# A change to a kernel

A Trainium2 kernel in raw Bass. Each change is traced through the code before it is run; then its result is given, and at the end why.

## The inputs

From the reference program:

~~~python
kernel_name = 'mk_gnn_preln_d1_gnn_r64_d9b134'
~~~

The reference program's inputs, by name, type and shape:

~~~text
x: float32 [50000, 256]
src: int32 [12500]
dst: int32 [12500]
edge_weight: float32 [12500]
node_vec: float32 [50000]
L0_gnn_gat_w: float32 [256, 256]
L0_gnn_gat_a_src: float32 [4, 64]
L0_gnn_gat_a_tgt: float32 [4, 64]
L0_gnn_gat_b: float32 [256]
L0_gnn_ln_local_g: float32 [256]
L0_gnn_ln_local_b: float32 [256]
L0_gnn_ln_global_g: float32 [256]
L0_gnn_ln_global_b: float32 [256]
L0_gnn_ln2_g: float32 [256]
L0_gnn_ln2_b: float32 [256]
L0_gnn_in_proj_w: float32 [512, 256]
L0_gnn_conv_w: float32 [256, 4]
L0_gnn_conv_b: float32 [256]
L0_gnn_x_proj_w: float32 [48, 256]
L0_gnn_dt_proj_w: float32 [256, 16]
L0_gnn_dt_proj_b: float32 [256]
L0_gnn_A_log: float32 [256, 16]
L0_gnn_D_param: float32 [256]
L0_gnn_out_proj_w: float32 [256, 256]
L0_gnn_wl: float32 [256, 256]
L0_gnn_wg: float32 [256, 256]
L0_gnn_ff1_w: float32 [512, 256]
L0_gnn_ff1_b: float32 [512]
L0_gnn_ff2_w: float32 [256, 512]
L0_gnn_ff2_b: float32 [256]
~~~

## The kernel

This version passes the check below. Parts that the changes do not touch are left out, as marked.

~~~python
from contextlib import ExitStack
import concourse.bass as bass
from concourse import mybir
ALU = mybir.AluOpType
ACT = mybir.ActivationFunctionType
AX_X = mybir.AxisListType.X
F32 = mybir.dt.float32
BF16 = mybir.dt.bfloat16
I32 = mybir.dt.int32
RMAX = bass.bass_isa.ReduceOp.max
P = 128
D = 256
HALVES = D // P
NH, FOUT = 4, 64
AW = D + NH
NS = 16
RANK = 16
TAPS = 4
CH = 512
SUB = CH // P
PLACES = P * CH
FF = 2 * D
EPS = 1e-5
BIG = 3.4028234e38
FAR = -3.0e38
LN_MAX = 1e18
AHEAD = 3
class Steps:
    def __init__(self, sem, names):
        self.sem, self.names = sem, names.split()
        self.place = {name: i + 1 for i, name in enumerate(self.names)}
    def start(self, eng):
        eng.sem_inc(self.sem, AHEAD * len(self.names))
    def at(self, c, name):
        return (c + AHEAD) * len(self.names) + self.place[name]
    def wait(self, eng, c, name):
        eng.wait_ge(self.sem, self.at(c, name))
    def done(self, ins, name):
        assert name in self.place
        ins.then_inc(self.sem, 1)
def build(nc, a, out):
    N = a["x"].shape[0]
    E = a["src"].shape[0]
    NC = -(-N // CH)
    ET = -(-E // P)
    ET += ET % 2
    NPAD = -(-(N + P) // P) * P
    assert N < PLACES and NC >= 5 and (NC - 2) % 3 == 0
    agg = nc.dram_tensor("agg_table", (NPAD, AW), F32, kind="Internal").ap()
    with ExitStack() as ctx:
        ctx.enter_context(nc.allow_non_contiguous_dma(reason="vectors by channel, a few hundred words each"))
        def sb(name, shape, dt=F32, c=ctx):
            return c.enter_context(nc.sbuf_tensor(name, shape, dt))
        def sem(name):
            return ctx.enter_context(nc.semaphore(name))
        ident = sb("ident", [P, P])
        eps_c = sb("eps_c", [P, 1])
        ones_row = sb("ones_row", [1, P])
        in_w = sb("in_w", [P, HALVES, 2 * D])
        xp_w = sb("xp_w", [P, HALVES, 2 * NS + RANK])
        dt_w = sb("dt_w", [2 * NS + RANK, D])
        out_w = sb("out_w", [P, HALVES, D])
        wl_w = sb("wl_w", [P, HALVES, D])
        wg_w = sb("wg_w", [P, HALVES, D])
# ... lines 65 to 67 left out
        LLG, LLB, LGG, LGB, DTB, DPR, CVB = range(7)
# ... lines 69 to 77 left out
        with p1:
            def s1(name, shape, dt=F32):
                return sb(name, shape, dt, p1)
            gat_wT = s1("gat_wT", [P, HALVES, D])
# ... lines 82 to 121 left out
            KI = s1("KI", [P, 2, 2, CH])
# ... lines 123 to 130 left out
            ps_deg = p1.enter_context(nc.psum_tensor("ps_deg", [P, CH], F32))
            ps_T = [p1.enter_context(nc.psum_tensor(f"ps_T{i}", [P, CH], F32)) for i in range(2)]
            ps_M = [p1.enter_context(nc.psum_tensor(f"ps_M{i}", [P, CH], F32)) for i in range(2)]
            ps_S = [p1.enter_context(nc.psum_tensor(f"ps_S{i}", [P, CH], F32)) for i in range(2)]
# ... lines 135 to 139 left out
            s_const = sem("s_const")
# ... lines 141 to 160 left out
            def whole(tile):
                return tile[tuple([slice(None)] * len(tile.shape))]
            def by_half(ap):
                return ap.rearrange("(k p) n -> p k n", p=P)
# ... lines 165 to 173 left out
            N_LOADS = len(weight_loads) + len(col_loads) + len(row_loads) + 2 + 2 * NH
# ... lines 175 to 184 left out
            KEY_BITS, ROW_BITS = 16, 9
            plan, cur, dve_ops, stages, turns = [], 0, 0, 0, 0
            def add(kind, k, dist, ops):
                nonlocal cur, dve_ops, stages, turns
                plan.append(dict(kind=kind, k=k, dist=dist, cur=cur, begin=dve_ops, end=dve_ops + ops,
                                 stages=stages, turns=turns))
                dve_ops += ops
                if kind == "stage":
                    stages += 1
                if kind == "turn":
                    turns += 1
                if kind != "sign":
                    cur = 1 - cur
# ... lines 198 to 211 left out
            def _(sp):
                sp.wait_ge(s_const, C_DST)
                for tile, name in ((src_i, "src"), (dst_i, "dst")):
                    if full_e:
                        sp.dma_start(tile[0:full_e, :], a[name][0:full_e * ET].rearrange("(p t) -> p t", t=ET))\
                          .then_inc(s_edges, 16)
                    if rest_e:
                        sp.dma_start(tile[full_e:full_e + 1, 0:rest_e],
                                     a[name][full_e * ET:E].rearrange("(p t) -> p t", p=1)).then_inc(s_edges, 16)
                sp.wait_ge(s_const, C_ABLK)
                for h in range(NH):
                    rows_h = slice(h * FOUT % P, h * FOUT % P + FOUT)
                    for j, name in enumerate(("gat_a_src", "gat_a_tgt")):
                        sp.dma_start(a_blk[rows_h, h * FOUT // P, j, h:h + 1],
                                     a[name][h, :].rearrange("(f o) -> f o", o=1)).then_inc(s_weights, 16)
                sp.wait_ge(s_const, C_KEYS)
                sp.dma_start(KI[0:full_n, 0, 0, :], a["noise"][0:full_n * CH].rearrange("(p t) -> p t", t=CH))\
                  .then_inc(s_noise, 16)
                if rest_n:
                    sp.dma_start(KI[full_n:full_n + 1, 0, 0, 0:rest_n],
                                 a["noise"][full_n * CH:N].rearrange("(p t) -> p t", p=1)).then_inc(s_noise, 16)
                for i in range(0, table_len, zero_len):
                    m = min(zero_len, table_len - i)
                    sp.dma_start(table[:, i:i + m], zeros[:, 0:m]).then_inc(s_table, 16)
                sp.wait_ge(s_table, 16 * table_dmas)
            @block.gpsimd
            def _(pool):
                ea_pool.start(pool)
                nc.gpsimd.memset(eps_c[:, :], EPS).then_inc(s_const, 1)
                nc.gpsimd.memset(ones_row[:, :], 1.0).then_inc(s_const, 1)
                nc.gpsimd.iota(iota_row[:, :], [[1, CH]], base=0, channel_multiplier=0,
                               allow_small_or_imprecise_dtypes=True).then_inc(s_const, 1)
                nc.gpsimd.iota(dump_f[:, :], [[1, 1]], base=N, channel_multiplier=1,
                               allow_small_or_imprecise_dtypes=True).then_inc(s_const, 1)
                nc.gpsimd.iota(part_i[:, :], [[1, ET]], base=0, channel_multiplier=ET).then_inc(s_const, 1)
                nc.gpsimd.memset(src_i[:, :], PLACES - 1).then_inc(s_const, 1)
                nc.gpsimd.memset(dst_i[:, :], N).then_inc(s_const, 1)
                nc.gpsimd.memset(zeros[:, :], 0.0).then_inc(s_const, 1)
                nc.gpsimd.memset(zeros_b[:, :], 0.0).then_inc(s_const, 1)
                nc.gpsimd.memset(a_blk[:, :, :, :], 0.0).then_inc(s_const, 1)
                nc.gpsimd.memset(KI[:, 0, 0, :], BIG).then_inc(s_const, 1)
                nc.gpsimd.iota(KI[:, 0, 1, :], [[1, CH]], base=0, channel_multiplier=CH,
                               allow_small_or_imprecise_dtypes=True).then_inc(s_const, 1)
                nc.gpsimd.iota(pl_i[:, :], [[1, CH]], base=0, channel_multiplier=CH).then_inc(s_const, 1)
                nc.gpsimd.memset(ident[:, :], 0.0)
                nc.gpsimd.memset(low_tri[:, :], 1.0)
                nc.gpsimd.memset(xe[:, :, :, :], 0.0)
                nc.gpsimd.memset(sel[:, :, :], 0.0).then_inc(s_const, 1)
                pool.wait_ge(s_const, C_MEM)
                nc.gpsimd.affine_select(out=ident[:, :], in_=ident[:, :], compare_op=ALU.not_equal, fill=1.0,
                                        base=0, pattern=[[-1, P]], channel_multiplier=1).then_inc(s_const, 1)
                nc.gpsimd.affine_select(out=low_tri[:, :], in_=low_tri[:, :], compare_op=ALU.is_gt, fill=0.0,
                                        base=0, pattern=[[-1, P]], channel_multiplier=1).then_inc(s_const, 1)
                for part in range(3):
                    pool.wait_ge(s_const, C_TRI + part)
                    nc.gpsimd.affine_select(out=sel[:, :, :], in_=sel[:, :, :], compare_op=ALU.not_equal, fill=1.0,
                                            base=-2 * NS * part, pattern=[[-1, 2 * NS], [0, P]],
                                            channel_multiplier=1).then_inc(s_const, 1)
                pool.wait_ge(s_edges, 16 * edge_dmas)
                with pool.Fori(0, ET // 2) as i:
                    ea_act.wait(pool, i - 1, "relu1")
                    ea_dve.wait(pool, i - 1, "stats")
                    nc.gpsimd.tensor_copy(ecur[:, :, 0], src_i[:, bass.ds(i * 2, 2)])
                    ea_pool.done(nc.gpsimd.tensor_copy(ecur[:, :, 1], dst_i[:, bass.ds(i * 2, 2)]), "idx")
                    ea_pool.wait(pool, i, "idx")
                    pool.wait_ge(s_const, C_SEL)
                    for b in range(2):
                        for j in range(2):
                            nc.gpsimd.indirect_dma_start(
                                xe[:, b, j, :], None, a["x"], bass.IndirectOffsetOnAxis(ecur[:, b, j:j + 1], 0),
                                bounds_check=N - 1, oob_is_err=False).then_inc(s_gath, 16)
                pool.wait_ge(s_max, 4)
                nc.gpsimd.partition_all_reduce(emax[:, 1:2], emax[:, 0:1], P, RMAX).then_inc(s_max, 1)
                pool.wait_ge(s_table, 16 * table_dmas)
                with pool.Fori(0, ET // 2) as i:
                    for b in range(2):
                        eb_act.wait(pool, i, f"sum{b}")
                        eb_dve.wait(pool, i, "idx")
                        pool.wait_ge(s_scat[1 - b], (i + b) * 16)
                        pool.wait_ge(s_const, C_SEL)
                        nc.gpsimd.indirect_dma_start(
                            agg, bass.IndirectOffsetOnAxis(eidx[:, b:b + 1], 0), esum[:, b, :], None,
                            bounds_check=NPAD - 1, oob_is_err=True, compute_op=ALU.add).then_inc(s_scat[b], 16)
                for b in range(2):
                    pool.wait_ge(s_scat[b], 16 * (ET // 2))
            @block.scalar
            def _(act):
                ea_act.start(act)
                eb_act.start(act)
                for tile, source in weight_loads:
                    act.dma_start(whole(tile), source).then_inc(s_weights, 16)
                act.dma_start(dt_w[2 * NS:2 * NS + RANK, :], a["dt_projT"]).then_inc(s_weights, 16)
                act.dma_start(ff1_b[:, :], a["ff1_b"].rearrange("(k p) -> p k", p=P)).then_inc(s_weights, 16)
                for i, name in col_loads:
# ... lines 306 to 317 left out
                nc.scalar.copy(row_bc[:, 2, :], ps_S[1][:, 0:D]).then_inc(s_prep_act, 1)
                act.wait_ge(s_const, C_EPS)
                with act.Fori(0, ET // 2) as i:
                    ea_dve.wait(act, i, "aggr")
                    ea_act.done(nc.scalar.activation(ers[:, :], emv[:, :, 1], ACT.Ln, bias=eps_c[:, :]), "ln")
                    ea_act.wait(act, i, "ln")
                    ea_act.done(nc.scalar.activation(ers[:, :], ers[:, :], ACT.Exp, scale=-0.5), "rstd")
                    ea_dve.wait(act, i, "nmr")
                    for b in range(2):
                        ea_pe.wait(act, i - 1, f"T{b}")
# ... lines 328 to 342 left out
                act.wait_ge(s_max, 6)
                nc.scalar.activation(eexp[:, :, :], elog[:, :, :], ACT.Exp, bias=emax[:, 2:3]).then_inc(s_max, 1)
                with act.Fori(0, ET // 2) as i:
                    for b in range(2):
# ... lines 347 to 430 left out
            def _(dve):
                ea_dve.start(dve)
                eb_dve.start(dve)
                dve.wait_ge(s_edges, 16 * edge_dmas)
                dve.wait_ge(s_const, C_SEL)
                nc.vector.tensor_single_scalar(eidx_hi[:, :], src_i[:, :], 9, ALU.logical_shift_right)
                nc.vector.tensor_single_scalar(eidx_lo[:, :], src_i[:, :], CH - 1, ALU.bitwise_and)
# ... lines 438 to 444 left out
                with dve.Fori(0, ET // 2) as i:
                    dve.wait_ge(s_gath, (i + 1) * 64)
                    ea_act.wait(dve, i - 1, "ln")
                    for q in range(4):
                        last = nc.vector.bn_stats(est[:, q, :], xe[:, q // 2, q % 2, :])
                    ea_dve.done(last, "stats")
                    ea_dve.wait(dve, i, "stats")
                    for q in range(4):
                        last = nc.vector.bn_aggr(emv[:, q, :], est[:, q, :])
                    ea_dve.done(last, "aggr")
                    ea_act.wait(dve, i, "rstd")
                    ea_act.wait(dve, i - 1, "relu1")
                    ea_dve.done(nc.vector.scalar_tensor_tensor(enm[:, :], emv[:, :, 0], -1.0, ers[:, :], ALU.mult,
                                                               ALU.mult), "nmr")
# ... lines 459 to 476 left out
                with dve.Fori(0, ET // 2) as i:
# ... lines 478 to 496 left out
                    eb_dve.done(nc.vector.scalar_tensor_tensor(pick[:, :], cnt[:, :], 1.0, gap[:, :], ALU.min,
                                                               ALU.mult), "pick")
                    eb_dve.wait(dve, i, "pick")
                    for b in range(2):
                        dve.wait_ge(s_scat[b], i * 16)
                    eb_dve.done(nc.vector.tensor_tensor(eidx[:, :], pick[:, :], pair, ALU.add), "idx")
# ... lines 503 to 508 left out
                def step(ins):
                    nonlocal ops
                    ops += 1
                    ins.then_inc(s_sort, 1)
# ... lines 513 to 544 left out
                        def sides(ap):
                            v = ap.rearrange("p x (g two d) -> p x g two d", two=2, d=d)
                            return v[:, :, :, 0, :], v[:, :, :, 1, :]
                        def half(ap):
                            return ap.rearrange("p (g d) -> p g d", d=d)
# ... lines 550 to 567 left out
        NRING = 3
        X = sb("X", [P, NRING, SUB, D])
        H0 = sb("H0", [P, NRING, SUB, D])
        idx = sb("idx", [P, NRING, SUB], I32)
        XS = sb("XS", [P, NRING, 2 * HALVES, CH])
        DT = sb("DT", [P, NRING, HALVES, CH])
        DTX = sb("DTX", [P, NRING, HALVES, CH])
        BC3 = sb("BC3", [3 * 2 * NS, NRING, CH], BF16)
        H0T = sb("H0T", [P, HALVES, CH])
        XCP = sb("XCP", [P, HALVES, TAPS - 1 + CH])
        AZ = sb("AZ", [P, 2 * HALVES, CH])
        EX = sb("EX", [P, 2 * HALVES, CH])
        R1 = sb("R1", [2 * NS, CH])
        MID = sb("MID", [2 * NS, CH], BF16)
        DTR = sb("DTR", [2 * NS + RANK, CH])
# ... lines 583 to 586 left out
        BS = sb("BS", [P, 2, CH])
        DB = sb("DB", [P, 2, HALVES, CH])
        HS = sb("HS", [P, 2, HALVES, CH])
        GS = sb("GS", [P, 2, HALVES, CH])
        last_h = sb("last_h", [P, NS, HALVES])
        AG = sb("AG", [P, SUB, AW])
        XB = sb("XB", [P, SUB, D])
        F1 = sb("F1", [P, FF // P, CH])
        YV = F1[:, 0:HALVES, :]
        HG = F1[:, HALVES:, :].rearrange("p h (u n) -> p (h u) n", n=D)
        RS = sb("RS", [P, SUB, D])
        DIFF = RS[:, :, :].rearrange("p (h u) n -> p h (u n)", h=HALVES)
        LV = sb("LV", [P, SUB, D])
        OUT = LV
        LM = sb("LM", [P, SUB, D])
        GT = LM[:, :, :].rearrange("p (h u) n -> p h (u n)", h=HALVES)
        HAT = sb("HAT", [P, HALVES, CH])
        HLT = sb("HLT", [P, HALVES, CH])
# ... lines 605 to 609 left out
        PSY = ctx.enter_context(nc.psum_tensor("PSY", [P, HALVES, CH], F32))
        PSA = ctx.enter_context(nc.psum_tensor("PSA", [P, HALVES, CH], F32))
        PSB = ctx.enter_context(nc.psum_tensor("PSB", [P, CH], F32))
        PSC = ctx.enter_context(nc.psum_tensor("PSC", [P, CH], F32))
        PSW = [ctx.enter_context(nc.psum_tensor(f"PSW{i}", [P, CH], F32)) for i in range(2)]
        s_x = sem("s_x")
        s_ag = sem("s_ag")
        s_out = sem("s_out")
        s_main = sem("s_main")
        r_pool = Steps(sem("r_pool"), "idx")
        r_act = Steps(sem("r_act"), "ln rstd relu h0T0 h0T1 in0 in1 in2 in3 e lnp sig dtr abs0 rel0 abs1 rel1 u L")
        r_dve = Steps(sem("r_dve"), "stats aggr nmr carry c0 c1 c2 c3 guard silu hi r1 mid mids lo q corr lsum dt dtx")
        r_pe = Steps(sem("r_pe"), "h0T0 h0T1 in0 in1 in2 in3 dbc dt0 dt1")
        DVE_B = [n for n in range(NS) if n % 4 == 2]
        POOL_B = [n for n in range(NS) if n not in DVE_B]
        def states(*names, of=range(NS)):
            return " ".join(f"{x}{n}" for n in of for x in names)
        c_pe_b = Steps(sem("c_pe_b"), states("B"))
# ... lines 628 to 639 left out
        PRE, POST = "pre", "post"
# ... lines 641 to 654 left out
        def bank(section, what):
            return [u[1:3] for u in uses].index((section, what)) % 2
        block = ctx.enter_context(nc.Block())
        def periods(eng, slot):
            def period(c, r, pre, scan, post):
                for n in range(NS):
                    slot(c, r, n, pre, scan, post)
            period(-1, NRING - 1, True, False, False)
            period(0, 0, True, True, False)
            with eng.Fori(0, (NC - 2) // 3) as i:
                for j in range(3):
                    period(i * 3 + (1 + j), (1 + j) % NRING, True, True, True)
            period(NC - 1, (NC - 1) % NRING, False, True, True)
            period(NC, NC % NRING, False, False, True)
        def rings(r):
            return (r + 1) % NRING, r, (r - 1) % NRING
        def back(c, n, k):
            return (c, n - k) if n >= k else (c - 1, n - k + NS)
        def wait_db(eng, c, n):
            (c_db_dve if n in DVE_B else c_db_pool).wait(eng, c, f"db{n}")
        def leads(n, pre, scan):
            return (scan and n < NS - 1) or (pre and n == NS - 1)
        def after(c, n, rp, rs):
            return (c, n + 1, rs) if n < NS - 1 else (c + 1, 0, rp)
        @block.gpsimd
        def _(pool):
            for st in (r_pool, o_pool):
                st.start(pool)
            c_db_pool.start(pool)
            nc.gpsimd.memset(last_h[:, :, :], 0.0)
            nc.gpsimd.memset(XCP[:, :, :], 0.0)
            nc.gpsimd.memset(X[:, :, :, :], 0.0)
            nc.gpsimd.memset(AG[:, :, :], 0.0).then_inc(s_main, 1)
            pool.wait_ge(s_main, 1)
            def gather(dst, table, r, s, bound):
                return nc.gpsimd.indirect_dma_start(dst, None, table, bass.IndirectOffsetOnAxis(idx[:, r, s:s + 1], 0),
                                                    bounds_check=bound, oob_is_err=False)
            def slot(c, r, n, pre, scan, post):
                rp, rs, ro = rings(r)
                if leads(n, pre, scan):
                    c1, n1, r1 = after(c, n, rp, rs)
                    if n1 in POOL_B:
                        if n1 == 0:
                            r_dve.wait(pool, c1, "dtx")
                        c_act_b.wait(pool, c1, f"B{n1}")
                        cb, nb = back(c1, n1, 2)
                        c_dve.wait(pool, cb, f"s1_{nb}")
                        pool.wait_ge(s_main, 1)
                        c_db_pool.done(nc.gpsimd.tensor_tensor(
                            DB[:, n1 % 2, :, :], DTX[:, r1, :, :],
                            BS[:, n1 % 2, :].unsqueeze(1).broadcast_to([P, HALVES, CH]), ALU.mult), f"db{n1}")
                if n == 0 and pre:
                    o_dve.wait(pool, c - 2, "fo")
                    o_pool.wait(pool, c - 2, "xb")
                    if post:
                        pool.wait_ge(s_out, (c - 1) * (16 * SUB))
                    r_pool.done(nc.gpsimd.tensor_copy(idx[:, rp, :].rearrange("p (s o) -> p s o", o=1),
                                                      perm[:, :, bass.ds(c + 1, 1)]), "idx")
                    r_pool.wait(pool, c + 1, "idx")
                    pool.wait_ge(s_main, 1)
                    for s in range(SUB):
                        gather(X[:, rp, s, :], a["x"], rp, s, N - 1).then_inc(s_x, 16)
                if n == 1 and post:
                    o_dve.wait(pool, c - 2, "loc")
                    pool.wait_ge(s_main, 1)
                    for s in range(SUB):
                        gather(AG[:, s, :], agg, ro, s, N - 1).then_inc(s_ag, 16)
                if n == 2 and post:
                    o_dve.wait(pool, c - 2, "locs")
                    pool.wait_ge(s_main, 1)
                    o_pool.done(nc.gpsimd.tensor_tensor(HG[:, :, :], H0[:, ro, :, :],
                                                        row_bc[:, GATB, :].unsqueeze(1).broadcast_to([P, SUB, D]),
                                                        ALU.add), "hg")
                if n == 4 and post:
                    o_dve.wait(pool, c - 2, "fo")
                    pool.wait_ge(s_main, 1)
                    o_pool.done(nc.gpsimd.tensor_tensor(XB[:, :, :], X[:, ro, :, :],
                                                        row_bc[:, LN2B, :].unsqueeze(1).broadcast_to([P, SUB, D]),
                                                        ALU.add), "xb")
                if n == 7 and post:
                    o_act.wait(pool, c - 1, "hLT1")
                    o_dve.wait(pool, c - 2, "gm")
                    pool.wait_ge(s_main, 1)
                    o_pool.done(nc.gpsimd.tensor_tensor(DIFF[:, :, :], HLT[:, :, :], HAT[:, :, :], ALU.subtract), "diff")
                if n == NS - 1 and post:
                    o_dve.wait(pool, c - 1, "fo")
                    pool.wait_ge(s_main, 1)
                    for s in range(SUB):
                        nc.gpsimd.indirect_dma_start(
                            out, bass.IndirectOffsetOnAxis(idx[:, ro, s:s + 1], 0), OUT[:, s, :], None,
                            bounds_check=N - 1, oob_is_err=False).then_inc(s_out, 16)
            periods(pool, slot)
            pool.wait_ge(s_out, NC * SUB * 16)
        @block.scalar
        def _(act):
            for st in (r_act, c_act_b, c_act_a, o_act):
                st.start(act)
            def slot(c, r, n, pre, scan, post):
                rp, rs, ro = rings(r)
                cp, co = c + 1, c - 1
                if scan:
                    for h in range(HALVES):
                        cb, nb = back(c, n, 1)
                        c_dve.wait(act, cb, f"s{h}_{nb}")
                        if n == 0 and h == 0:
                            r_dve.wait(act, c, "dt")
                        c_act_a.done(nc.scalar.activation(PSA[:, h, :], DT[:, rs, h, :], ACT.Exp,
                                                          scale=a_neg[:, h, n:n + 1]), f"a{h}_{n}")
                if leads(n, pre, scan):
                    c1, n1, _ = after(c, n, rp, rs)
                    if n1 in POOL_B:
                        c_pe_b.wait(act, c1, f"B{n1}")
                        wait_db(act, *back(c1, n1, 2))
                        if n1 - 2 in DVE_B:
                            wait_db(act, *back(c1, n1, 4))
                        c_act_b.done(nc.scalar.copy(BS[:, n1 % 2, :], PSB[:, :]), f"B{n1}")
                if post:
# ... lines 772 to 800 left out
                    if n == 8:
                        for h in range(HALVES):
# ... lines 803 to 805 left out
                            o_act.done(nc.scalar.activation(GT[:, h, :], PSW[bank(POST, f"gate{h}")][:, :], ACT.Exp,
                                                            scale=-1.0), f"g{h}")
                        o_dve.wait(act, co, "guard")
                        o_act.done(nc.scalar.activation(GT[:, :, :], GT[:, :, :], ACT.Ln, bias=1.0), "glnp")
                        o_act.wait(act, co, "glnp")
# ... lines 811 to 823 left out
                if pre:
                    if n == 2:
                        r_dve.wait(act, cp, "aggr")
                        r_act.done(nc.scalar.activation(rs_p[:, :], mv_p[:, :, 1], ACT.Ln, bias=eps_c[:, :]), "ln")
                        r_act.wait(act, cp, "ln")
                        r_act.done(nc.scalar.activation(rs_p[:, :], rs_p[:, :], ACT.Exp, scale=-0.5), "rstd")
                        r_dve.wait(act, cp, "nmr")
                        o_dve.wait(act, c - 2, "res1")
                        o_pool.wait(act, c - 2, "hg")
# ... lines 833 to 842 left out
                    if n == 4:
                        for h in range(HALVES):
                            r_pe.wait(act, cp, f"in{h}")
                            r_dve.wait(act, cp, "carry")
                            r_act.done(nc.scalar.copy(XCP[:, h, TAPS - 1:], PSW[bank(PRE, f"in{h}")][:, :]), f"in{h}")
                    if n == 5:
                        for h in range(2, 2 + HALVES):
                            r_pe.wait(act, cp, f"in{h}")
                            r_dve.wait(act, c, "dt")
                            r_act.done(nc.scalar.copy(AZ[:, h, :], PSW[bank(PRE, f"in{h}")][:, :]), f"in{h}")
                    if n == 7:
                        r_dve.wait(act, cp, "c3")
                        r_act.wait(act, cp, "in3")
                        r_act.done(nc.scalar.activation(EX[:, :, :], AZ[:, :, :], ACT.Exp, scale=-1.0), "e")
                        r_dve.wait(act, cp, "guard")
                        r_act.done(nc.scalar.activation(EX[:, :, :], EX[:, :, :], ACT.Ln, bias=1.0), "lnp")
                    if n == 8:
                        r_act.wait(act, cp, "lnp")
                        r_act.done(nc.scalar.activation(EX[:, :, :], EX[:, :, :], ACT.Exp, scale=-1.0), "sig")
                    if n == 9:
# ... lines 863 to 865 left out
                    if n == 10:
                        for h in range(HALVES):
                            r_pe.wait(act, cp, f"dt{h}")
                            if h == 0:
                                r_dve.wait(act, cp, "silu")
                            w = PSW[bank(PRE, f"dt{h}")][:, :]
                            r_act.done(nc.scalar.activation(EX[:, h, :], w, ACT.Abs, bias=cols[:, DTB, h:h + 1]),
                                       f"abs{h}")
                            r_act.done(nc.scalar.activation(EX[:, 2 + h, :], w, ACT.Relu, bias=cols[:, DTB, h:h + 1]),
                                       f"rel{h}")
                        r_act.wait(act, cp, "abs1")
                        r_act.done(nc.scalar.activation(EX[:, 0:2, :], EX[:, 0:2, :], ACT.Exp, scale=-1.0), "u")
                        r_act.wait(act, cp, "u")
                        r_act.done(nc.scalar.activation(AZ[:, 0:2, :], EX[:, 0:2, :], ACT.Ln, bias=1.0), "L")
            periods(act, slot)
        @block.tensor
        def _(pe):
            for st in (r_pe, c_pe_b, c_pe_c, c_pe_y, o_pe):
                st.start(pe)
            def broadcast(ps, r, row):
                return nc.tensor.matmul(ps[:, :], sel[:, row, :], BC3[:, r, :], start=True, stop=True)
            def sum_y(c, n):
                c_dve.wait(pe, c, f"g{n}")
                if n == 0:
                    o_dve.wait(pe, c - 1, "y2")
                for h in range(HALVES):
                    last = nc.tensor.matmul(PSY[:, h, :], ident[:, :], GS[:, n % 2, h, :], start=(n == 0),
                                            stop=(n == NS - 1))
                c_pe_y.done(last, f"y{n}")
            def free_bank(u, c, pre, scan, post):
                kinds = {PRE: 1, POST: -1}
                for v in range(u - 2, -1, -2):
                    if (pre if uses[v][1] == PRE else post):
                        uses[v][3].wait(pe, c + kinds[uses[v][1]], uses[v][4])
                        return
                same_bank = [v for v in range(len(uses)) if v % 2 == u % 2]
                for v in reversed(same_bank):
                    if uses[v][1] == POST or scan or pre:
                        uses[v][3].wait(pe, c - 1 + kinds[uses[v][1]], uses[v][4])
                        return
            def slot(c, r, n, pre, scan, post):
                rp, rs, ro = rings(r)
                cp, co = c + 1, c - 1
                if leads(n, pre, scan):
# ... lines 910 to 915 left out
                    if n1 == 0:
                        r_dve.wait(pe, c1, "lo")
                    c_pe_b.done(broadcast(PSB, r1, n1), f"B{n1}")
                if scan:
# ... lines 920 to 926 left out
                for u, (at, section, what, _, _) in enumerate(uses):
# ... lines 928 to 972 left out
                    if what.startswith("h0T"):
                        r_act.wait(pe, cp, "relu")
                        for s in range(SUB):
                            last = nc.tensor.transpose(w[:, s * P:(s + 1) * P], H0[:, rp, s, h * P:(h + 1) * P],
                                                       ident[:, :])
                        r_pe.done(last, what)
                    if what.startswith("in"):
                        r_act.wait(pe, cp, "h0T1")
                        for k in range(HALVES):
                            last = nc.tensor.matmul(w[:, :], in_w[:, k, h * P:(h + 1) * P], H0T[:, k, :],
                                                    start=(k == 0), stop=(k == HALVES - 1))
                        r_pe.done(last, what)
                    if what == "dbc":
                        r_dve.wait(pe, cp, "silu")
                        for k in range(HALVES):
                            last = nc.tensor.matmul(w[0:2 * NS + RANK, :], xp_w[:, k, :], XS[:, rp, k, :],
                                                    start=(k == 0), stop=(k == HALVES - 1))
                        r_pe.done(last, what)
                    if what in ("dt0", "dt1"):
                        r_act.wait(pe, cp, "dtr")
                        r_pe.done(nc.tensor.matmul(w[:, :], dt_w[2 * NS:, h * P:(h + 1) * P], DTR[2 * NS:, :],
                                                   start=True, stop=True), what)
            periods(pe, slot)
        @block.vector
        def _(dve):
            for st in (r_dve, c_dve, c_db_dve, o_dve):
                st.start(dve)
            dve.wait_ge(s_main, 1)
            def stats(st, rows_of, tile_s, tile_m, c, names):
                for s in range(SUB):
                    last = nc.vector.bn_stats(tile_s[:, s, :], rows_of(s))
                st.done(last, names[0])
                st.wait(dve, c, names[0])
                for s in range(SUB):
                    last = nc.vector.bn_aggr(tile_m[:, s, :], tile_s[:, s, :])
                st.done(last, names[1])
            def slot(c, r, n, pre, scan, post):
                rp, rs, ro = rings(r)
                cp, co = c + 1, c - 1
                if scan:
# ... lines 1013 to 1032 left out
                if post:
# ... lines 1034 to 1090 left out
                        o_dve.done(nc.vector.tensor_scalar(GT[:, :, :], GT[:, :, :], LN_MAX, None, ALU.min), "guard")
# ... lines 1092 to 1097 left out
                    if n == 13:
                        banks = [PSW[bank(POST, f"ff2_{b}")][:, :].rearrange("p (s n) -> p s n", s=2) for b in range(2)]
                        for b in range(2):
                            o_pe.wait(dve, co, f"ff2_{b}")
                            for s in range(2):
                                last = nc.vector.bn_stats(st_o[:, 2 * b + s, :], banks[b][:, s, :])
                            o_dve.done(last, f"st2{'ab'[b]}")
                        o_dve.wait(dve, co, "st2b")
                        for s in range(SUB):
                            last = nc.vector.bn_aggr(mv_o[:, s, :], st_o[:, s, :])
                        o_dve.done(last, "ag2")
                        o_act.wait(dve, co, "rs2")
                        o_dve.done(nc.vector.scalar_tensor_tensor(nm_o[:, :], mv_o[:, :, 0], -1.0, rs_o[:, :], ALU.mult,
                                                                  ALU.mult), "nm2")
                        o_dve.wait(dve, co, "nm2")
# ... lines 1113 to 1124 left out
                if pre:
                    if n == 2:
                        dve.wait_ge(s_x, (cp + 1) * (16 * SUB))
                        stats(r_dve, lambda s: X[:, rp, s, :], st_p, mv_p, cp, ("stats", "aggr"))
                        r_act.wait(dve, cp, "rstd")
                        r_dve.done(nc.vector.scalar_tensor_tensor(nm_p[:, :], mv_p[:, :, 0], -1.0, rs_p[:, :], ALU.mult,
                                                                  ALU.mult), "nmr")
                    if n == 3:
                        r_dve.wait(dve, c, "c3")
                        r_dve.done(nc.vector.tensor_copy(XCP[:, :, 0:TAPS - 1], XCP[:, :, CH:CH + TAPS - 1]), "carry")
                    if n == 6:
                        r_act.wait(dve, cp, "in1")
                        r_dve.wait(dve, c, "lsum")
                        for h in range(HALVES):
                            last = nc.vector.tensor_scalar(AZ[:, h, :], XCP[:, h, TAPS - 1:], conv_w[:, h, TAPS - 1:TAPS],
                                                           cols[:, CVB, h:h + 1], ALU.mult, ALU.add)
                        r_dve.done(last, "c0")
                        for t in range(1, TAPS):
                            r_dve.wait(dve, cp, f"c{t - 1}")
# ... lines 1144 to 1150 left out
                        r_dve.done(nc.vector.tensor_scalar(EX[:, :, :], EX[:, :, :], LN_MAX, None, ALU.min), "guard")
                    if n == 8:
                        r_act.wait(dve, cp, "sig")
                        r_dve.done(nc.vector.tensor_tensor(XS[:, rp, :, :], AZ[:, :, :], EX[:, :, :], ALU.mult), "silu")
                    if n == 9:
                        r_pe.wait(dve, cp, "dbc")
                        w = PSW[bank(PRE, "dbc")][0:2 * NS, :]
                        r_dve.done(nc.vector.tensor_copy(BC3[0:2 * NS, rp, :], w), "hi")
                        r_dve.wait(dve, cp, "hi")
                        r_act.wait(dve, cp, "dtr")
                        r_dve.done(nc.vector.tensor_tensor(R1[:, :], w, BC3[0:2 * NS, rp, :], ALU.subtract), "r1")
                        r_dve.wait(dve, cp, "r1")
                        r_dve.done(nc.vector.tensor_copy(MID[:, :], R1[:, :]), "mid")
                        r_dve.wait(dve, cp, "mid")
                        r_dve.done(nc.vector.tensor_copy(BC3[2 * NS:4 * NS, rp, :], MID[:, :]), "mids")
                        r_dve.done(nc.vector.tensor_tensor(BC3[4 * NS:6 * NS, rp, :], R1[:, :], MID[:, :], ALU.subtract),
                                   "lo")
                    if n == 11:
                        r_act.wait(dve, cp, "u")
                        r_dve.done(nc.vector.tensor_scalar(AZ[:, 2:4, :], EX[:, 0:2, :], 1.0, -1.0, ALU.add, ALU.add), "q")
                        r_dve.wait(dve, cp, "q")
                        r_dve.done(nc.vector.tensor_tensor(AZ[:, 2:4, :], EX[:, 0:2, :], AZ[:, 2:4, :], ALU.subtract),
                                   "corr")
                        r_dve.wait(dve, cp, "corr")
                        r_act.wait(dve, cp, "L")
                        r_dve.done(nc.vector.tensor_tensor(AZ[:, 2:4, :], AZ[:, 0:2, :], AZ[:, 2:4, :], ALU.add), "lsum")
                    if n == 12:
                        r_dve.wait(dve, cp, "lsum")
                        r_dve.done(nc.vector.tensor_tensor(DT[:, rp, :, :], AZ[:, 2:4, :], EX[:, 2:4, :], ALU.add), "dt")
                        r_dve.wait(dve, cp, "dt")
                        r_dve.done(nc.vector.tensor_tensor(DTX[:, rp, :, :], DT[:, rp, :, :], XS[:, rp, 0:2, :], ALU.mult),
                                   "dtx")
            periods(dve, slot)
def kernel(**inputs):
    import numpy as np
# ... lines 1186 to 1202 left out
    aps = {k[3:]: nc.dram_tensor(k, v.shape, mybir.dt.from_np(v.dtype), kind="ExternalInput").ap()
           for k, v in arrays.items()}
    out = nc.dram_tensor("out_x", arrays["in_x"].shape, F32, kind="ExternalOutput").ap()
# ... lines 1206 to 1208 left out
~~~

## The check

Each version is built for the chip and then run in the instruction-level simulator with its race detector on. The run must end, and the outputs must be finite and agree with the reference within bounds. A version can fail by a data race, a semaphore race, a deadlock, NaN or inf, wrong values, a read of memory that it has not written, or a refusal by the build. The simulator fills memory that was never written with NaN and refuses most reads of bytes that still belong to an earlier tile.

## Change 1, to the kernel above

~~~diff
--- before.py
+++ after.py
@@ -24,6 +24,7 @@
 BIG = 3.4028234e38
 FAR = -3.0e38
 LN_MAX = 1e18
+SMALL = 1 / 256
 AHEAD = 3
 class Steps:
     def __init__(self, sem, names):
@@ -53,8 +54,13 @@
             return c.enter_context(nc.sbuf_tensor(name, shape, dt))
         def sem(name):
             return ctx.enter_context(nc.semaphore(name))
+        s_alone = sem("s_alone")
+        def alone(eng):
+            eng.sem_inc(s_alone, 1)
         ident = sb("ident", [P, P])
         eps_c = sb("eps_c", [P, 1])
+        one_c = sb("one_c", [P, 1])
+        mhalf_c = sb("mhalf_c", [P, 1])
         ones_row = sb("ones_row", [1, P])
         in_w = sb("in_w", [P, HALVES, 2 * D])
         xp_w = sb("xp_w", [P, HALVES, 2 * NS + RANK])
@@ -274,7 +280,7 @@
                     nc.gpsimd.tensor_copy(ecur[:, :, 0], src_i[:, bass.ds(i * 2, 2)])
                     ea_pool.done(nc.gpsimd.tensor_copy(ecur[:, :, 1], dst_i[:, bass.ds(i * 2, 2)]), "idx")
                     ea_pool.wait(pool, i, "idx")
-                    pool.wait_ge(s_const, C_SEL)
+                    alone(pool)
                     for b in range(2):
                         for j in range(2):
                             nc.gpsimd.indirect_dma_start(
@@ -288,7 +294,7 @@
                         eb_act.wait(pool, i, f"sum{b}")
                         eb_dve.wait(pool, i, "idx")
                         pool.wait_ge(s_scat[1 - b], (i + b) * 16)
-                        pool.wait_ge(s_const, C_SEL)
+                        alone(pool)
                         nc.gpsimd.indirect_dma_start(
                             agg, bass.IndirectOffsetOnAxis(eidx[:, b:b + 1], 0), esum[:, b, :], None,
                             bounds_check=NPAD - 1, oob_is_err=True, compute_op=ALU.add).then_inc(s_scat[b], 16)
@@ -296,6 +302,7 @@
                     pool.wait_ge(s_scat[b], 16 * (ET // 2))
             @block.scalar
             def _(act):
+                nc.scalar.preload_act_table_set("natural_log_exp_and_others")
                 ea_act.start(act)
                 eb_act.start(act)
                 for tile, source in weight_loads:
@@ -449,6 +456,7 @@
                         last = nc.vector.bn_stats(est[:, q, :], xe[:, q // 2, q % 2, :])
                     ea_dve.done(last, "stats")
                     ea_dve.wait(dve, i, "stats")
+                    alone(dve)
                     for q in range(4):
                         last = nc.vector.bn_aggr(emv[:, q, :], est[:, q, :])
                     ea_dve.done(last, "aggr")
@@ -616,9 +624,9 @@
         s_ag = sem("s_ag")
         s_out = sem("s_out")
         s_main = sem("s_main")
-        r_pool = Steps(sem("r_pool"), "idx")
-        r_act = Steps(sem("r_act"), "ln rstd relu h0T0 h0T1 in0 in1 in2 in3 e lnp sig dtr abs0 rel0 abs1 rel1 u L")
-        r_dve = Steps(sem("r_dve"), "stats aggr nmr carry c0 c1 c2 c3 guard silu hi r1 mid mids lo q corr lsum dt dtx")
+        r_pool = Steps(sem("r_pool"), "idx tu series")
+        r_act = Steps(sem("r_act"), "ln rstd relu h0T0 h0T1 in0 in1 in2 in3 e lnp sig dtr abs0 rel0 abs1 rel1 u w L t")
+        r_dve = Steps(sem("r_dve"), "stats aggr nmr carry c0 c1 c2 c3 guard silu hi r1 mid mids lo small corr lsum pick dt dtx")
         r_pe = Steps(sem("r_pe"), "h0T0 h0T1 in0 in1 in2 in3 dbc dt0 dt1")
         DVE_B = [n for n in range(NS) if n % 4 == 2]
         POOL_B = [n for n in range(NS) if n not in DVE_B]
@@ -681,6 +689,8 @@
             for st in (r_pool, o_pool):
                 st.start(pool)
             c_db_pool.start(pool)
+            nc.gpsimd.memset(one_c[:, :], 1.0)
+            nc.gpsimd.memset(mhalf_c[:, :], -0.5)
             nc.gpsimd.memset(last_h[:, :, :], 0.0)
             nc.gpsimd.memset(XCP[:, :, :], 0.0)
             nc.gpsimd.memset(X[:, :, :, :], 0.0)
@@ -699,7 +709,7 @@
                         c_act_b.wait(pool, c1, f"B{n1}")
                         cb, nb = back(c1, n1, 2)
                         c_dve.wait(pool, cb, f"s1_{nb}")
-                        pool.wait_ge(s_main, 1)
+                        alone(pool)
                         c_db_pool.done(nc.gpsimd.tensor_tensor(
                             DB[:, n1 % 2, :, :], DTX[:, r1, :, :],
                             BS[:, n1 % 2, :].unsqueeze(1).broadcast_to([P, HALVES, CH]), ALU.mult), f"db{n1}")
@@ -711,34 +721,42 @@
                     r_pool.done(nc.gpsimd.tensor_copy(idx[:, rp, :].rearrange("p (s o) -> p s o", o=1),
                                                       perm[:, :, bass.ds(c + 1, 1)]), "idx")
                     r_pool.wait(pool, c + 1, "idx")
-                    pool.wait_ge(s_main, 1)
+                    alone(pool)
                     for s in range(SUB):
                         gather(X[:, rp, s, :], a["x"], rp, s, N - 1).then_inc(s_x, 16)
                 if n == 1 and post:
                     o_dve.wait(pool, c - 2, "loc")
-                    pool.wait_ge(s_main, 1)
+                    alone(pool)
                     for s in range(SUB):
                         gather(AG[:, s, :], agg, ro, s, N - 1).then_inc(s_ag, 16)
                 if n == 2 and post:
                     o_dve.wait(pool, c - 2, "locs")
-                    pool.wait_ge(s_main, 1)
+                    alone(pool)
                     o_pool.done(nc.gpsimd.tensor_tensor(HG[:, :, :], H0[:, ro, :, :],
                                                         row_bc[:, GATB, :].unsqueeze(1).broadcast_to([P, SUB, D]),
                                                         ALU.add), "hg")
                 if n == 4 and post:
                     o_dve.wait(pool, c - 2, "fo")
-                    pool.wait_ge(s_main, 1)
+                    alone(pool)
                     o_pool.done(nc.gpsimd.tensor_tensor(XB[:, :, :], X[:, ro, :, :],
                                                         row_bc[:, LN2B, :].unsqueeze(1).broadcast_to([P, SUB, D]),
                                                         ALU.add), "xb")
                 if n == 7 and post:
                     o_act.wait(pool, c - 1, "hLT1")
                     o_dve.wait(pool, c - 2, "gm")
-                    pool.wait_ge(s_main, 1)
+                    alone(pool)
                     o_pool.done(nc.gpsimd.tensor_tensor(DIFF[:, :, :], HLT[:, :, :], HAT[:, :, :], ALU.subtract), "diff")
+                if n == 11 and pre:
+                    r_act.wait(pool, c + 1, "t")
+                    alone(pool)
+                    r_pool.done(nc.gpsimd.tensor_tensor(DT[:, rp, :, :], DT[:, rp, :, :], EX[:, 0:2, :], ALU.mult), "tu")
+                    r_pool.wait(pool, c + 1, "tu")
+                    alone(pool)
+                    r_pool.done(nc.gpsimd.scalar_tensor_tensor(DT[:, rp, :, :], DT[:, rp, :, :], 1.0, EX[:, 0:2, :],
+                                                               ALU.add, ALU.mult), "series")
                 if n == NS - 1 and post:
                     o_dve.wait(pool, c - 1, "fo")
-                    pool.wait_ge(s_main, 1)
+                    alone(pool)
                     for s in range(SUB):
                         nc.gpsimd.indirect_dma_start(
                             out, bass.IndirectOffsetOnAxis(idx[:, ro, s:s + 1], 0), OUT[:, s, :], None,
@@ -747,6 +765,7 @@
             pool.wait_ge(s_out, NC * SUB * 16)
         @block.scalar
         def _(act):
+            nc.scalar.preload_act_table_set("natural_log_exp_and_others")
             for st in (r_act, c_act_b, c_act_a, o_act):
                 st.start(act)
             def slot(c, r, n, pre, scan, post):
@@ -876,6 +895,9 @@
                         r_act.wait(act, cp, "abs1")
                         r_act.done(nc.scalar.activation(EX[:, 0:2, :], EX[:, 0:2, :], ACT.Exp, scale=-1.0), "u")
                         r_act.wait(act, cp, "u")
+                        r_act.done(nc.scalar.activation(AZ[:, 2:4, :], EX[:, 0:2, :], ACT.Identity, bias=one_c[:, :]), "w")
+                        r_act.done(nc.scalar.activation(DT[:, rp, :, :], EX[:, 0:2, :], ACT.Identity, scale=1.0 / 3,
+                                                        bias=mhalf_c[:, :]), "t")
                         r_act.done(nc.scalar.activation(AZ[:, 0:2, :], EX[:, 0:2, :], ACT.Ln, bias=1.0), "L")
             periods(act, slot)
         @block.tensor
@@ -1003,6 +1025,7 @@
                     last = nc.vector.bn_stats(tile_s[:, s, :], rows_of(s))
                 st.done(last, names[0])
                 st.wait(dve, c, names[0])
+                alone(dve)
                 for s in range(SUB):
                     last = nc.vector.bn_aggr(tile_m[:, s, :], tile_s[:, s, :])
                 st.done(last, names[1])
@@ -1103,6 +1126,7 @@
                                 last = nc.vector.bn_stats(st_o[:, 2 * b + s, :], banks[b][:, s, :])
                             o_dve.done(last, f"st2{'ab'[b]}")
                         o_dve.wait(dve, co, "st2b")
+                        alone(dve)
                         for s in range(SUB):
                             last = nc.vector.bn_aggr(mv_o[:, s, :], st_o[:, s, :])
                         o_dve.done(last, "ag2")
@@ -1134,7 +1158,7 @@
                         r_dve.done(nc.vector.tensor_copy(XCP[:, :, 0:TAPS - 1], XCP[:, :, CH:CH + TAPS - 1]), "carry")
                     if n == 6:
                         r_act.wait(dve, cp, "in1")
-                        r_dve.wait(dve, c, "lsum")
+                        r_dve.wait(dve, c, "dt")
                         for h in range(HALVES):
                             last = nc.vector.tensor_scalar(AZ[:, h, :], XCP[:, h, TAPS - 1:], conv_w[:, h, TAPS - 1:TAPS],
                                                            cols[:, CVB, h:h + 1], ALU.mult, ALU.add)
@@ -1166,16 +1190,21 @@
                         r_dve.done(nc.vector.tensor_tensor(BC3[4 * NS:6 * NS, rp, :], R1[:, :], MID[:, :], ALU.subtract),
                                    "lo")
                     if n == 11:
-                        r_act.wait(dve, cp, "u")
-                        r_dve.done(nc.vector.tensor_scalar(AZ[:, 2:4, :], EX[:, 0:2, :], 1.0, -1.0, ALU.add, ALU.add), "q")
-                        r_dve.wait(dve, cp, "q")
-                        r_dve.done(nc.vector.tensor_tensor(AZ[:, 2:4, :], EX[:, 0:2, :], AZ[:, 2:4, :], ALU.subtract),
-                                   "corr")
+                        r_act.wait(dve, cp, "w")
+                        r_dve.done(nc.vector.tensor_scalar(DTX[:, rp, :, :], EX[:, 0:2, :], SMALL, None, ALU.is_lt), "small")
+                        r_dve.done(nc.vector.scalar_tensor_tensor(AZ[:, 2:4, :], AZ[:, 2:4, :], -1.0, EX[:, 0:2, :],
+                                                                  ALU.add, ALU.subtract), "corr")
+                    if n == 12:
+                        r_act.wait(dve, cp, "L")
                         r_dve.wait(dve, cp, "corr")
-                        r_act.wait(dve, cp, "L")
-                        r_dve.done(nc.vector.tensor_tensor(AZ[:, 2:4, :], AZ[:, 0:2, :], AZ[:, 2:4, :], ALU.add), "lsum")
-                    if n == 12:
+                        r_dve.done(nc.vector.tensor_tensor(AZ[:, 2:4, :], AZ[:, 0:2, :], AZ[:, 2:4, :], ALU.subtract),
+                                   "lsum")
+                    if n == 13:
+                        r_pool.wait(dve, cp, "series")
                         r_dve.wait(dve, cp, "lsum")
+                        r_dve.done(nc.vector.copy_predicated(AZ[:, 2:4, :], DTX[:, rp, :, :].bitcast(I32), DT[:, rp, :, :]), "pick")
+                    if n == 14:
+                        r_dve.wait(dve, cp, "pick")
                         r_dve.done(nc.vector.tensor_tensor(DT[:, rp, :, :], AZ[:, 2:4, :], EX[:, 2:4, :], ALU.add), "dt")
                         r_dve.wait(dve, cp, "dt")
                         r_dve.done(nc.vector.tensor_tensor(DTX[:, rp, :, :], DT[:, rp, :, :], XS[:, rp, 0:2, :], ALU.mult),
~~~

### Trace

1. The diff, hunk by hunk.
   - Constant `SMALL = 1/256`.
   - Semaphore `s_alone` and helper `alone`; tiles `one_c` and `mhalf_c`, `[P,1]` each.
   - Pool edge loops: `wait_ge(s_const, C_SEL)` becomes `alone(pool)`, twice.
   - An activation table preload in both scalar blocks.
   - `alone(dve)` before three groups of `bn_aggr`.
   - `r_pool` becomes `"idx tu series"`. `r_act` now ends `"u w L t"`. `r_dve` loses `q` and gains `small` and `pick`.
   - Pool memsets for the two new constants; the `s_main` waits become `alone`.
   - Pool at n = 11: `tu` and `series` on `DT[:, rp]` and `EX[:, 0:2]`.
   - ACT at n = 10: `w` into `AZ[:, 2:4]` and `t` into `DT[:, rp]`, both before `L`.
   - DVE at n = 6 waits for `dt` instead of `lsum`.
   - DVE at n = 11 to 14: `small`, `corr`, `lsum`, `pick`, `dt`, `dtx`.

2. Is `s_alone` raced? Pool and DVE both increment it, but no printed line waits on it, so no wait can be met by the wrong increment.

3. Do the removed waits leave something open? In the first edge loop, `C_MEM` is waited before the selects, so the `xe` memset is covered; `s_edges` covers the index loads. `sel` is not touched by the gathers, and DVE still waits for `C_SEL` itself. The scatter loop still waits for `sum`, `idx` and `s_scat`. In the second block `pool.wait_ge(s_main, 1)` stands before `periods`, so the later repeats were already met. Nothing opens.

4. Who writes `one_c` and `mhalf_c` before ACT reads them? Two Pool memsets do, ahead of the AG memset that increments `s_main`. The Trainium skill says each Q7 core takes its own 16 partitions and an instruction completes when all eight cores are done; AG's increment therefore follows the earlier memsets. DVE waits for `s_main` at its start, and ACT's chain passes through `r_dve` `aggr`. Closed.

5. Is the new arithmetic right? `w` = u + 1. `corr` = (w − 1) − u, the negative of the old one, and `lsum` = L − `corr`, which is the old sum. `t` = u/3 − 1/2, `tu` = t·u, and `series` = (tu + 1)·u = u − u²/2 + u³/3, a fair log(1 + u) below 1/256. The mask is 1.0 or 0.0, whose bits are nonzero or zero. The values agree if the ordering holds. Operands are SBUF tiles starting at partition 0, and Pool touches no PSUM. The Trainium skill does not say whether Pool takes `scalar_tensor_tensor`.

6. Is reuse of `DT[:, rp]`, `DTX[:, rp]` and `EX` ordered? For c + 1 the ring slot last held c − 2, whose scan ended a period earlier. Pool's reads of EX end before `pick`, which waits for `series`. `dt` follows `pick`, and the next `c0` waits for `dt`. The next EX write, `e`, waits for `c3`. ACT's next AZ[2:4] write at n = 5 waits for `dt`. Closed.

7. Do the step names match issue order? `Steps.at` turns a name into a count by its place in the string. The places in `r_act` are: ln 1, rstd 2, relu 3, h0T0 4, h0T1 5, in0..in3 6–9, e 10, lnp 11, sig 12, dtr 13, abs0 14, rel0 15, abs1 16, rel1 17, u 18, w 19, L 20, t 21. `done` only asserts that the name exists and adds 1. The ACT code at n = 10 issues `"u"`, then `"w"`, then `"t"`, then `"L"`. So the real counts are u 18, w 19, t 20, L 21. `L` and `t` are exchanged.

8. What does the exchange do to each waiter? Pool's `r_act.wait(pool, c + 1, "t")` asks for 21, which comes only after the Ln: late but safe. DVE's `r_act.wait(dve, cp, "L")` at n = 12 asks for 20, which is reached when the Identity writing DT completes. With 21 names and AHEAD 3, chunk 0 has base 63: the wait is for 83, while the Ln brings 84. DVE may then run `lsum`, which reads `AZ[:, 0:2, :]`, while ACT's Ln is still writing it.

9. Does another line order `lsum` after the Ln? `corr` depends only on `w` and on DVE's own work. The `PSW` waits ahead of `lsum` come earlier than the Ln. In a middle period the omitted DVE scan lines may wait for `a{h}_12`, issued on ACT after the Ln, and that could cover it there. In the first period, `period(-1, NRING - 1, True, False, False)`, scan and post are False, so those branches cannot run. DVE there goes from n = 11's `corr` to n = 12's two waits and `lsum`; the wait on Pool's `series` comes only at n = 13, after `lsum`. No printed wait remains that asks `r_act` for 84 before this read.

10. Would the other counts be disturbed? `r_dve` issues lo, small, corr, lsum, pick, dt, dtx, which matches its string. `r_pool` issues idx at n = 0, then tu and series at n = 11, which matches too. Each total is right, so later chunks stay aligned and there is no deadlock.

11. Forecast. The read of `AZ[:, 0:2, :]` by `lsum` for chunk 0 and ACT's write of it by Ln are unordered, on every build of the schedule, because the count for `L` is met by `t`. A race detector should report this before values are compared. A build refusal of the Pool or predicated instruction is the lesser possibility, with no line pointing to it.

Verdict before the run: it fails with a data race (chance of passing: 4 in 100).

### Result

The version was refused by the build.

~~~text
ValueError: I-3263: Engine Pool is invalid for TensorScalarPtr instruction. Must be DVE. A scalar_tensor_tensor runs only on the Vector engine (DVE), and the compiler refuses the program. Use nc.vector.scalar_tensor_tensor
  line 764, in _: periods(pool, slot)
  line 670, in periods: period(-1, NRING - 1, True, False, False)
  line 669, in period: slot(c, r, n, pre, scan, post)
  line 755, in slot: r_pool.done(nc.gpsimd.scalar_tensor_tensor(DT[:, rp, :, :], DT[:, rp, :, :], 1.0, EX[:, 0:2, :],
~~~

## Trying a fix

I-3263 at line 755 refuses a `TensorScalarPtr` instruction on Pool: `series` is built with `nc.gpsimd.scalar_tensor_tensor`, which runs only on DVE. Change 1 added it at n = 11, and the first period, with c = -1 and pre True, already builds it. Its value is (tu + 1)·u. A repair that keeps the work on Pool has to supply that value with instructions that Pool takes; since it equals tu·u + u, two `tensor_tensor` calls, the form Pool already uses, do so. The intermediate result needs its own step and wait. Steps 7 to 9 also name a fault the refusal hid: `r_act` lists L as 20 and t as 21, while the issue order is t, then L. For chunk 0, `lsum` waits for 83, but Ln brings 84. The string must follow the issue order.

~~~diff
--- before.py
+++ after.py
@@ -625,6 +625,6 @@
         s_out = sem("s_out")
         s_main = sem("s_main")
-        r_pool = Steps(sem("r_pool"), "idx tu series")
-        r_act = Steps(sem("r_act"), "ln rstd relu h0T0 h0T1 in0 in1 in2 in3 e lnp sig dtr abs0 rel0 abs1 rel1 u w L t")
+        r_pool = Steps(sem("r_pool"), "idx tu tuu series")
+        r_act = Steps(sem("r_act"), "ln rstd relu h0T0 h0T1 in0 in1 in2 in3 e lnp sig dtr abs0 rel0 abs1 rel1 u w t L")
         r_dve = Steps(sem("r_dve"), "stats aggr nmr carry c0 c1 c2 c3 guard silu hi r1 mid mids lo small corr lsum pick dt dtx")
         r_pe = Steps(sem("r_pe"), "h0T0 h0T1 in0 in1 in2 in3 dbc dt0 dt1")
@@ -753,6 +753,8 @@
                     r_pool.wait(pool, c + 1, "tu")
                     alone(pool)
-                    r_pool.done(nc.gpsimd.scalar_tensor_tensor(DT[:, rp, :, :], DT[:, rp, :, :], 1.0, EX[:, 0:2, :],
-                                                               ALU.add, ALU.mult), "series")
+                    r_pool.done(nc.gpsimd.tensor_tensor(DT[:, rp, :, :], DT[:, rp, :, :], EX[:, 0:2, :], ALU.mult), "tuu")
+                    r_pool.wait(pool, c + 1, "tuu")
+                    alone(pool)
+                    r_pool.done(nc.gpsimd.tensor_tensor(DT[:, rp, :, :], DT[:, rp, :, :], EX[:, 0:2, :], ALU.add), "series")
                 if n == NS - 1 and post:
                     o_dve.wait(pool, c - 1, "fo")
~~~

Pool now issues only `tensor_tensor` for the series, each after the previous write of `DT` is counted. `r_pool` has four names and four increments per chunk, in order idx, tu, tuu, series. `r_act` puts t at 20 and L at 21, so `lsum` waits for 84 in chunk 0. Rounding of tu·u + u differs slightly, which the bounds should absorb. The remaining risk is a refusal of `copy_predicated`, built later, or a fault in left-out lines. Chance of passing: 85 in 100.

The patched version passed the check.

The run confirms that Pool takes the two `tensor_tensor` calls and that the whole version passes; it was not run on a chip. The patch cures the refusal for the check and keeps the series on Pool, at the price of a third Pool instruction and one more wait before `pick`. Another place would be `nc.vector.scalar_tensor_tensor`, as the message proposes, with its step moved to `r_dve`. The reordered `r_act` string was never tested alone.

## Why change 1 failed

The deciding rule comes from the message: `scalar_tensor_tensor` belongs to the Vector engine alone. Before the change, every printed use of it was on `nc.vector`, which protected these lines. The change gave Pool its first one.

The second rule is that of `Steps`: `at` counts by a name's place in the string and `done` adds 1 whatever the name, so the string must follow the issue order. Before the change `L` was both the last name and the last instruction issued. This fault was never reached by a run of its own.

On a chip. The build refuses this version, so no program exists and nothing reaches a chip.

The trace in hindsight. Step 11 went wrong: it forecast a race and called a refusal "the lesser possibility, with no line pointing to it". The arithmetic of step 5 holds, but that step left open whether Pool takes the instruction. The printed code gave a hint: the printed Pool compute calls of the passing code are `tensor_tensor`, `tensor_copy`, `memset`, `iota`, `affine_select` and `partition_all_reduce`. That shows an untried use, while the rule itself is stated only by the message.

The deciding steps that hold for the second fault are 7 and 8. The refusal came before any simulation, so no run showed the race they forecast. The patched version mends both places at once, so its pass does not prove the race either. Ranked by which is met first, a refusal comes before any race.

To carry over. When a change puts an instruction on an engine that the passing code never uses for it, settle whether the builder allows that engine before ranking any race. Where names in a counted list, or the instructions they count, are added or moved, compare the list with the issue order too.
